# A change to a kernel

A Trainium2 kernel in Tile for eight cores. Each change is traced through the code before it is run; then its result is given, and at the end why.

## The inputs

From the reference program:

~~~python
kernel_name = 'mk_prb_d1_jaxref_r8_2c0a81'
_drawn_inputs = setup_float32
def setup_float32(seed: int=0):
    np.random.seed(seed)
    _w = jnp.asarray
    def _L0_attn_setup():
        import jax, jax.numpy as jnp
        import numpy as np
        B, L, DIM = (4, 512, 128)
        H, DQK, DV, DINNER, CHUNK = (16, 64, 64, 64, 64)
        BASE_LR, BASE_WD = (0.001, 0.9)
        key = jax.random.key(0)
        ks = jax.random.split(key, 9)
        def s(k, shape, scale):
            return jax.random.normal(k, shape, jnp.float32) * scale
        return {'x': jax.random.normal(ks[0], (B, L, DIM), jnp.float32), 'Wq': s(ks[1], (H * DQK, DIM), DIM ** (-0.5)), 'Wk': s(ks[2], (H * DQK, DIM), DIM ** (-0.5)), 'Wv': s(ks[3], (H * DV, DIM), DIM ** (-0.5)), 'Wlr': s(ks[4], (2 * H, DIM), DIM ** (-0.5)), 'Wbeta': s(ks[5], (2 * H, DIM), DIM ** (-0.5)), 'Wo': s(ks[6], (DIM, H * DV), (H * DV) ** (-0.5)), 'W_in_init': s(ks[7], (1, DINNER, H, DQK), DQK ** (-0.5)), 'W_out_init': s(ks[8], (1, DINNER, H, DV), DINNER ** (-0.5))}
    _L0_attn_in = _L0_attn_setup()
    def _L0_ffn_setup():
        import jax, jax.numpy as jnp
        import numpy as np
        TOP_P = 0.8
        B, T, H, F, E = (2, 256, 128, 512, 8)
        key = jax.random.key(0)
        k0, k1, k2, k3 = jax.random.split(key, 4)
        x = jax.random.normal(k0, (B, T, H), jnp.float32)
        Wr = jax.random.normal(k1, (H, E), jnp.float32) * 0.02
        br = jnp.zeros((E,), jnp.float32)
        W1 = jax.random.normal(k2, (E, H, F), jnp.float32) * 0.02
        b1 = jnp.zeros((E, F), jnp.float32)
        W2 = jax.random.normal(k3, (E, F, H), jnp.float32) * 0.02
        b2 = jnp.zeros((E, H), jnp.float32)
        return {'x': x, 'Wr': Wr, 'br': br, 'W1': W1, 'b1': b1, 'W2': W2, 'b2': b2}
    _L0_ffn_in = _L0_ffn_setup()
    _d = {'L0_attn_x': _L0_attn_in['x'], 'L0_attn_Wq': _L0_attn_in['Wq'], 'L0_attn_Wk': _L0_attn_in['Wk'], 'L0_attn_Wv': _L0_attn_in['Wv'], 'L0_attn_Wlr': _L0_attn_in['Wlr'], 'L0_attn_Wbeta': _L0_attn_in['Wbeta'], 'L0_attn_Wo': _L0_attn_in['Wo'], 'L0_attn_W_in_init': _L0_attn_in['W_in_init'], 'L0_attn_W_out_init': _L0_attn_in['W_out_init'], 'L0_ffn_Wr': _L0_ffn_in['Wr'], 'L0_ffn_br': _L0_ffn_in['br'], 'L0_ffn_W1': _L0_ffn_in['W1'], 'L0_ffn_b1': _L0_ffn_in['b1'], 'L0_ffn_W2': _L0_ffn_in['W2'], 'L0_ffn_b2': _L0_ffn_in['b2']}
    _x0 = _d['L0_attn_x']
    _d['L0_attn_x'] = jax.random.normal(jax.random.fold_in(jax.random.key(0), 1), (8, 1024, 128), dtype=_x0.dtype)
    del _x0
    return _d
def setup_float32(seed=0):
    import zlib
    import numpy as np
    out = dict(_drawn_inputs(seed))
    spreads = {'L0_ffn_br': (0.0, 0.382), 'L0_ffn_b1': (0.0, 0.8), 'L0_ffn_b2': (0.0, 0.267)}
    factors = {'L0_attn_Wq': 8.0,
     'L0_attn_Wk': 8.0,
     'L0_attn_Wv': 8.0,
     'L0_attn_Wlr': 8.0,
     'L0_attn_Wbeta': 8.0,
     'L0_attn_Wo': 8.0,
     'L0_attn_W_in_init': 8.0,
     'L0_attn_W_out_init': 8.0,
     'L0_ffn_W1': 2.801,
     'L0_ffn_Wr': 2.851}
    for name, (base, spread) in spreads.items():
        noise = np.random.default_rng([zlib.crc32(name.encode()), seed]).standard_normal(out[name].shape)
        drawn = base * np.exp(spread * noise) if base else spread * noise
        out[name] = jnp.asarray(drawn.astype(out[name].dtype))
    for name, factor in factors.items():
        out[name] = (out[name] * factor).astype(out[name].dtype)
    return out
def setup_inputs():
    return {k: jnp.asarray(v).astype(jnp.bfloat16) for k, v in setup_float32(0).items()}
~~~

## The kernel

This version passes the check below.

~~~python
from concourse import mybir
import concourse.bass as bass
F32 = mybir.dt.float32
BF = mybir.dt.bfloat16
FH = mybir.dt.float16
ALU = mybir.AluOpType
ACT = mybir.ActivationFunctionType
AX = mybir.AxisListType
NT = 8
NCH = 16
NE = 8
def input_shard_spec():
    return {"L0_attn_x": (("core_a", "core_b", "hbm"), None, None)}
def kernel(tc, ins, outs):
    nc = tc.nc
    out = outs[0]
    V, S, G, T = nc.vector, nc.scalar, nc.gpsimd, nc.tensor
    x_d = ins["L0_attn_x"]
    def bc(ap, n):
        sh = list(ap.shape) + [n]
        return ap.unsqueeze(len(ap.shape)).to_broadcast(sh)
    from contextlib import ExitStack
    with ExitStack() as st:
        ep = st.enter_context
        cst = ep(tc.sbuf_pool(name="cst", bufs=1))
        wk = ep(tc.sbuf_pool(name="wk", bufs=2))
        wk3 = ep(tc.sbuf_pool(name="wk3", bufs=2))
        early = ExitStack()
        tmp = early.enter_context(tc.sbuf_pool(name="tmp", bufs=1))
        pz = ep(tc.psum_pool(name="pz", bufs=1))
        po = ep(tc.psum_pool(name="po", bufs=1))
        py = ep(tc.psum_pool(name="py", bufs=1))
        pf = ep(tc.psum_pool(name="pf", bufs=2))
        dr = ep(tc.tile_pool(name="dr", bufs=1, space=bass.MemoryType.DRAM))
        def grp(gi):
            return pz.tile([128, 2, 512], F32, name=f"fl{gi}", offset=gi * 4096)
        def side(gi, w):
            return pz.tile([128, 8, 64], F32, name=f"z{w}{gi}", offset=gi * 4096 + w * 2048)
        rr = [0]
        def any_pair():
            rr[0] += 1
            return grp(rr[0] % 2)
        def pfb(shape):
            return pf.tile(shape, F32, name="pf_t", tag="f")
        x_sb = cst.tile([128, NT, 128], BF, name="x_sb")
        for h in range(2):
            nc.sync.dma_start(out=x_sb[:, h * 4:(h + 1) * 4, :],
                              in_=x_d[0, h * 512:(h + 1) * 512].rearrange("(t p) d -> p t d", p=128))
        wT = {nm: cst.tile([128, 1024], BF, name=nm + "T") for nm in ("Wk", "Wq", "Wv")}
        def load_t(nm):
            nc.sync.dma_start_transpose(out=wT[nm][:], in_=ins["L0_attn_" + nm][:, :])
        wlb = cst.tile([64, 128], BF, name="wlb")
        nc.scalar.dma_start(out=wlb[0:32, :], in_=ins["L0_attn_Wlr"][:, :])
        nc.scalar.dma_start(out=wlb[32:64, :], in_=ins["L0_attn_Wbeta"][:, :])
        wrhs = cst.tile([128, 72], BF, name="wrhs")
        nc.scalar.dma_start(out=wrhs[:, 64:72], in_=ins["L0_ffn_Wr"][:, :])
        br_b = cst.tile([128, NE], BF, name="br_b")
        nc.scalar.dma_start(out=br_b[:], in_=ins["L0_ffn_br"][:].unsqueeze(0).to_broadcast([128, NE]))
        b1r = cst.tile([NE, 512], BF, name="b1r")
        nc.scalar.dma_start(out=b1r[:], in_=ins["L0_ffn_b1"][:, :])
        b2 = cst.tile([NE, 128], BF, name="b2")
        nc.scalar.dma_start(out=b2[:], in_=ins["L0_ffn_b2"][:, :])
        load_t("Wk")
        win0 = tmp.tile([64, 1024], BF, name="win0")
        nc.sync.dma_start(out=win0[:], in_=ins["L0_attn_W_in_init"][0].rearrange("a h d -> a (h d)"))
        wout0 = tmp.tile([64, 1024], BF, name="wout0")
        nc.sync.dma_start(out=wout0[:], in_=ins["L0_attn_W_out_init"][0].rearrange("a h d -> a (h d)"))
        load_t("Wv")
        load_t("Wq")
        w1 = cst.tile([128, NE, 512], BF, name="w1")
        nc.sync.dma_start(out=w1[:], in_=ins["L0_ffn_W1"].rearrange("e h f -> h e f"))
        w2 = cst.tile([128, NE, 4, 128], BF, name="w2")
        nc.sync.dma_start(out=w2[:], in_=ins["L0_ffn_W2"].rearrange("e (p t) h -> p e t h", t=4))
        woT = cst.tile([128, 8, 128], BF, name="woT")
        nc.sync.dma_start_transpose(out=woT[:], in_=ins["L0_attn_Wo"][:, :])
        ET = mybir.EngineType
        ep(tc.manual_schedule(engines={ET.PE, ET.DVE, ET.Activation, ET.Pool}))
        def misc(shape):
            rr[0] += 1
            return py.tile(shape, F32, name="y_t", tag="y") if rr[0] % 2 else po.tile(shape, F32, name="o_t", tag="ob")
        ident = cst.tile([128, 128], BF, name="ident")
        idf = cst.tile([128, 128], F32, name="idf")
        V.memset(idf[:], 1.0)
        G.affine_select(out=idf[:], in_=idf[:], compare_op=ALU.is_equal, fill=0.0, base=0,
                        pattern=[[-1, 128]], channel_multiplier=1)
        nhalf = cst.tile([128, NT], F32, name="nhalf")
        G.memset(nhalf[:], -0.5)
        ones64 = cst.tile([128, 128], BF, name="ones64")
        V.memset(ones64[:], 1.0 / 64.0)
        cmat = cst.tile([128, 128], BF, name="cmat")
        V.memset(cmat[:], -1.0 / 128.0)
        sel = cst.tile([NE, NE, 128], BF, name="sel")
        V.memset(sel[:], 1.0 / 128.0)
        ltri = cst.tile([128, NE, NE], F32, name="ltri")
        V.memset(ltri[:], 1.0)
        V.tensor_copy(out=ident[:], in_=idf[:])
        wup = misc([128, 512])
        def warm(n, w=512):
            for _ in range(n):
                T.matmul(wup[:, 0:w], lhsT=ones64[:], rhs=ones64[:, 0:1].to_broadcast([128, w]), start=True, stop=True)
        warm(8)
        id2 = cst.tile([128, 64], BF, name="id2")
        V.tensor_copy(out=id2[0:64, :], in_=idf[0:64, 0:64])
        V.tensor_copy(out=id2[64:128, :], in_=idf[64:128, 64:128])
        V.tensor_tensor(out=cmat[:], in0=cmat[:], in1=ident[:], op=ALU.add)
        st6 = cst.tile([128, NT, 6], F32, name="st6")
        mv = cst.tile([128, NT, 2], F32, name="mv")
        rstd = cst.tile([128, NT], F32, name="rstd")
        veps = cst.tile([128, NT], F32, name="veps")
        xn = cst.tile([128, NT, 128], FH, name="xn")
        xnT = cst.tile([128, 1024], FH, name="xnT")
        def stats(h):
            hs = slice(h * 4, h * 4 + 4)
            for t in range(h * 4, h * 4 + 4):
                V.bn_stats(out=st6[:, t, :], in_=x_sb[:, t, :])
            for t in range(h * 4, h * 4 + 4):
                V.bn_aggr(out=mv[:, t, :], in_=st6[:, t, :])
            V.tensor_scalar(out=veps[:, hs], in0=mv[:, hs, 1], scalar1=1e-5, scalar2=None, op0=ALU.add)
            G.tensor_tensor(out=rstd[:, hs], in0=veps[:, hs], in1=nhalf[:, hs], op=ALU.pow)
        def norm(h):
            ps = pfb([128, 512])
            for t in range(h * 4, h * 4 + 4):
                V.tensor_scalar(out=xn[:, t, :], in0=x_sb[:, t, :], scalar1=mv[:, t, 0:1], scalar2=rstd[:, t:t + 1],
                                op0=ALU.subtract, op1=ALU.mult)
                T.matmul(ps[:, (t % 4) * 128:(t % 4 + 1) * 128], lhsT=xn[:, t, :], rhs=ident[:], start=(t % 4 == 0),
                         stop=(t % 4 == 3), skip_group_check=True)
                warm(1, 256)
            S.activation(out=xnT[:, h * 512:(h + 1) * 512], in_=ps[:], func=ACT.Copy)
        ps = misc([128, 64])
        T.matmul(ps[:], lhsT=wlb[:], rhs=ident[0:64, 0:64], start=True, stop=True)
        stats(0)
        stats(1)
        V.tensor_copy(out=wrhs[:, 0:64], in_=ps[:])
        norm(0)
        norm(1)
        G.affine_select(out=sel[:], in_=sel[:], compare_op=ALU.is_equal, fill=0.0, base=0, pattern=[[-1, NE], [0, 128]],
                        channel_multiplier=1)
        G.affine_select(out=ltri[:], in_=ltri[:], compare_op=ALU.is_ge, fill=0.0, base=0, pattern=[[1, NE], [-1, NE]],
                        channel_multiplier=0)
        th = cst.tile([128, NT, 64], BF, name="th")
        lg = cst.tile([128, NT, NE], F32, name="lg")
        pss = []
        for h in range(2):
            ps = misc([128, 4, 128])
            pss.append(ps)
            for i in range(4):
                t = h * 4 + i
                T.matmul(ps[:, i, 0:72], lhsT=xnT[:, t * 128:(t + 1) * 128], rhs=wrhs[:], start=(i == 0), stop=(i == 3),
                         skip_group_check=True)
            V.tensor_tensor(out=lg[:, h * 4:h * 4 + 4, :], in0=ps[:, :, 64:72],
                            in1=br_b[:].unsqueeze(1).to_broadcast([128, 4, NE]), op=ALU.add)
        mx = cst.tile([128, NT], F32, name="mx")
        V.tensor_reduce(out=mx[:], in_=lg[:], axis=AX.X, op=ALU.max, negate=True)
        V.tensor_tensor(out=lg[:], in0=lg[:], in1=bc(mx[:], NE), op=ALU.add)
        for h in range(2):
            S.activation(out=th[:, h * 4:h * 4 + 4, :], in_=pss[h][:, :, 0:64], func=ACT.Tanh, scale=0.5)
        pr = cst.tile([128, NT, NE], F32, name="pr")
        S.activation(out=pr[:], in_=lg[:], func=ACT.Exp)
        qT = cst.tile([128, NCH, 8, 64], FH, name="qT")
        kT = cst.tile([128, NCH, 8, 64], FH, name="kT")
        vT = cst.tile([128, NCH, 8, 64], BF, name="vT")
        kN = cst.tile([128, NCH, 4, 128], FH, name="kN")
        vN = cst.tile([128, NCH, 4, 128], BF, name="vN")
        def silu_pair(nm, dst, h, jj):
            ps = any_pair()
            for i in range(2):
                j = jj * 2 + i
                T.matmul(ps[:, i, :], lhsT=wT[nm][:, j * 128:(j + 1) * 128], rhs=xnT[:, h * 512:(h + 1) * 512],
                         start=True, stop=True)
            S.activation(out=dst[:, h * 8:h * 8 + 8, jj * 2:jj * 2 + 2, :].rearrange("p c j n -> p j c n"),
                         in_=ps[:].rearrange("p j (c n) -> p j c n", n=64), func=ACT.Silu)
        def v_one(h, j):
            ps = pfb([128, 512])
            T.matmul(ps[:], lhsT=wT["Wv"][:, j * 128:(j + 1) * 128], rhs=xnT[:, h * 512:(h + 1) * 512], start=True, stop=True)
            V.tensor_copy(out=vT[:, h * 8:h * 8 + 8, j, :], in_=ps[:].rearrange("p (c n) -> p c n", n=64))
        def flip_dma(dst, src, c):
            nc.sync.dma_start_transpose(out=dst[:, c:c + 2].rearrange("p c a f -> p (c a) f"),
                                        in_=src[:, c:c + 2].rearrange("p c j n -> p (c j n)"))
        wdA = cst.tile([128, NCH, 2, 8], F32, name="wdA")
        rtA = cst.tile([128, NCH, 2, 8], F32, name="rtA")
        def rates(ch):
            ps = misc([128, NT, 64])
            T.matmul(ps[:], lhsT=ones64[ch * 64:ch * 64 + 64, :], rhs=th[ch * 64:ch * 64 + 64, :, :], start=True, stop=True,
                     tile_position=(ch * 64, 0))
            for h2 in range(2):
                p_ = slice(h2 * 64, h2 * 64 + 64)
                V.tensor_scalar(out=wdA[p_].rearrange("p (t c) q j -> p c t (q j)", c=2)[:, ch],
                                in0=ps[p_, :, 32:64].rearrange("p t (k b) -> p b t k", b=2)[:, h2],
                                scalar1=0.45, scalar2=0.45, op0=ALU.mult, op1=ALU.add)
                V.tensor_scalar(out=rtA[p_].rearrange("p (t c) q j -> p c t (q j)", c=2)[:, ch],
                                in0=ps[p_, :, 0:32].rearrange("p t (k b) -> p b t k", b=2)[:, h2],
                                scalar1=-0.0005, scalar2=-0.0005, op0=ALU.mult, op1=ALU.add)
        state = [None, None]
        def init_state(gi):
            state[gi] = wk.tile([128, 2, 4, 64], FH, name=f"st{gi}")
            ps = misc([128, 2, 4, 64])
            for w_, src in enumerate((win0, wout0)):
                for jl in range(4):
                    j = gi * 4 + jl
                    T.matmul(ps[:, w_, jl, :], lhsT=src[:, j * 128:(j + 1) * 128], rhs=ident[0:64, 0:64],
                             start=(w_ == 0 and jl == 0), stop=(w_ == 1 and jl == 3), skip_group_check=True)
            V.tensor_copy(out=state[gi][:], in_=ps[:])
        gtm = tmp.tile([128, NT, NE, NE], F32, name="gtm")
        eqm = tmp.tile([128, NT, NE, NE], F32, name="eqm")
        sm = cst.tile([128, NT], F32, name="sm")
        cum = cst.tile([128, NT, NE], F32, name="cum")
        fst = cst.tile([128, NT, NE], F32, name="fst")
        gateb = cst.tile([128, NT, NE], FH, name="gateb")
        gT = cst.tile([NE, 1024], FH, name="gT")
        gd = dr.tile([NE, 1024], FH, name="gd")
        gx = {(h, e): cst.tile([128, 512], FH, name=f"gx{h}_{e}") for h in range(2) for e in range(NE)}
        def route_a():
            V.tensor_reduce(out=sm[:], in_=pr[:], axis=AX.X, op=ALU.add)
            V.reciprocal(out=sm[:], in_=sm[:])
            V.tensor_tensor(out=pr[:], in0=pr[:], in1=bc(sm[:], NE), op=ALU.mult)
            pe = bc(pr[:], NE)
            pj = pr[:].unsqueeze(2).to_broadcast([128, NT, NE, NE])
            V.tensor_tensor(out=gtm[:], in0=pj, in1=pe, op=ALU.is_gt)
            V.tensor_tensor(out=eqm[:], in0=pj, in1=pe, op=ALU.is_equal)
            G.tensor_tensor(out=eqm[:].rearrange("p t e j -> p t (e j)"), in0=eqm[:].rearrange("p t e j -> p t (e j)"),
                            in1=ltri[:].rearrange("p e j -> p (e j)").unsqueeze(1).to_broadcast([128, NT, NE * NE]), op=ALU.mult)
            G.tensor_tensor(out=gtm[:], in0=gtm[:], in1=eqm[:], op=ALU.add)
            G.tensor_tensor(out=gtm[:], in0=gtm[:], in1=pj, op=ALU.mult)
        def route_b():
            V.tensor_reduce(out=cum[:], in_=gtm[:], axis=AX.X, op=ALU.add)
            V.tensor_scalar(out=cum[:], in0=cum[:], scalar1=0.8, scalar2=None, op0=ALU.is_lt)
            V.tensor_scalar(out=fst[:], in0=pr[:], scalar1=0.8, scalar2=None, op0=ALU.is_ge)
            V.tensor_tensor(out=cum[:], in0=cum[:], in1=fst[:], op=ALU.max)
            V.tensor_tensor(out=gateb[:], in0=pr[:], in1=cum[:], op=ALU.mult)
        def route_c(h):
            hs = slice(h * 512, h * 512 + 512)
            ps = misc([NE, 512])
            for i in range(4):
                T.matmul(ps[:, i * 128:(i + 1) * 128], lhsT=gateb[:, h * 4 + i, :], rhs=ident[:], start=(i == 0), stop=(i == 3),
                         skip_group_check=True)
            V.tensor_copy(out=gT[:, hs], in_=ps[:])
            nc.sync.dma_start(out=gd[:, hs], in_=gT[:, hs])
        def route_d(h):
            hs = slice(h * 512, h * 512 + 512)
            for e in range(NE):
                nc.sync.dma_start(out=gx[h, e][:], in_=gd[e:e + 1, hs].to_broadcast([128, 512]))
        xn1 = cst.tile([128, 1024], FH, name="xn1")
        w1p = cst.tile([128, NE, 512], FH, name="w1p")
        def w1_prep(e, act=False):
            ps = (pfb if act else misc)([128, 512])
            T.matmul(ps[:], lhsT=cmat[:], rhs=w1[:, e, :], start=True, stop=False)
            T.matmul(ps[:], lhsT=sel[:, e, :], rhs=b1r[:], start=False, stop=True)
            if act:
                S.activation(out=w1p[:, e, :], in_=ps[:], func=ACT.Copy)
            else:
                V.tensor_copy(out=w1p[:, e, :], in_=ps[:])
        sp = [(nm, dst, h, jj) for h in range(2) for nm, dst in (("Wk", kT), ("Wq", qT)) for jj in range(4)]
        extra = {
            1: [lambda: rates(0), lambda: rates(1)],
            2: [route_a, lambda: init_state(0)],
            3: [lambda: v_one(0, 0), lambda: init_state(1)],
            4: [lambda: v_one(0, 1), lambda: w1_prep(0)],
            5: [lambda: v_one(0, 2), lambda: v_one(0, 3)],
            6: [lambda: v_one(0, 4), lambda: v_one(0, 5)],
            7: [lambda: v_one(0, 6)],
            8: [lambda: v_one(0, 7), lambda: w1_prep(1)],
            9: [route_b, lambda: v_one(1, 0)],
            10: [lambda: v_one(1, 1)],
            11: [lambda: route_c(0), lambda: route_c(1), lambda: v_one(1, 2)],
            12: [lambda: v_one(1, 3), lambda: v_one(1, 4)],
            13: [lambda: v_one(1, 5)],
            14: [lambda: v_one(1, 6), lambda: w1_prep(2)],
            15: [lambda: v_one(1, 7), lambda: w1_prep(3)]}
        for n in range(16):
            silu_pair(*sp[n])
            for f in extra.get(n, []):
                f()
            if n == 2:
                for h in range(2):
                    G.tensor_scalar(out=xn1[:, h * 512:h * 512 + 512], in0=xnT[:, h * 512:h * 512 + 512], scalar1=1.0, scalar2=None,
                                    op0=ALU.add)
            if n == 3:
                for c in range(0, 8, 2):
                    flip_dma(kN, kT, c)
            if n == 8:
                for c in range(0, 8, 2):
                    flip_dma(vN, vT, c)
            if n == 11:
                route_d(0)
                for c in range(8, 16, 2):
                    flip_dma(kN, kT, c)
        for c in range(8, 16, 2):
            flip_dma(vN, vT, c)
        route_d(1)
        early.close()
        mp = ep(tc.sbuf_pool(name="mp", bufs=1))
        acc = cst.tile([128, NT, 128], F32, name="acc")
        mine = cst.tile([128, NT, 128], BF, name="mine")
        att = cst.tile([128, NT, 128], F32, name="att")
        HV = (0, 64)
        ulist = [(h, e, f) for h in range(2) for e in range(NE) for f in range(4)]
        fh, fr = {}, {}
        Yt = [None]
        def ffn_g(h, e):
            hs = slice(h * 512, h * 512 + 512)
            V.tensor_tensor(out=gx[h, e][:], in0=gx[h, e][:], in1=xn1[:, hs], op=ALU.mult)
        def ffn_h(u):
            if u >= len(ulist):
                return
            h, e, f = ulist[u]
            ps = pfb([128, 512])
            T.matmul(ps[:], lhsT=w1p[:, e, :].rearrange("p (a t) -> p t a", t=4)[:, f, :], rhs=gx[h, e][:],
                     start=True, stop=True)
            fh[u] = ps
        def ffn_r(u):
            if u >= len(ulist):
                return
            ht = mp.tile([128, 512], BF, name="ht", bufs=5)
            S.activation(out=ht[:], in_=fh.pop(u)[:], func=ACT.Relu)
            fr[u] = ht
        def ffn_y(u):
            if u >= len(ulist):
                return
            h, e, f = ulist[u]
            ht = fr.pop(u)
            if e == 0 and f == 0:
                Yt[0] = py.tile([128, 4, 128], F32, name="Y", tag="y")
                for i in range(4):
                    t = h * 4 + i
                    T.matmul(Yt[0][:, i, :], lhsT=ident[:], rhs=x_sb[:, t, :], start=(i == 0), stop=False, skip_group_check=True)
                    T.matmul(Yt[0][:, i, :], lhsT=gT[:, t * 128:(t + 1) * 128], rhs=b2[:], start=False, stop=False, skip_group_check=True)
            last = e == NE - 1 and f == 3
            for i in range(4):
                T.matmul(Yt[0][:, i, :], lhsT=ht[:, i * 128:(i + 1) * 128], rhs=w2[:, e, f, :], start=False, stop=last,
                         skip_group_check=True)
            if last:
                V.tensor_copy(out=acc[:, h * 4:h * 4 + 4, :], in_=Yt[0][:])
        ots = {}
        ob = po.tile([128, 2, 4, 64], F32, name="ob", tag="ob")
        class Step:
            def __init__(s, i):
                s.c, s.g = i // 2, i % 2
                s.last = s.c == NCH - 1
                s.j0 = s.g * 4
                s.B0 = s.B1 = None
            def quads(s, dst, lhs, rhs, start0):
                for b in range(4):
                    for r0 in HV:
                        T.matmul(dst(r0, b), lhsT=lhs(r0, b), rhs=rhs(r0, b), start=(start0 and b == 0), stop=(not start0 or b == 3),
                                 tile_position=(r0, r0), skip_group_check=True)
            def decay(s):
                if s.last:
                    return
                s.tm = wk.tile([128, 2, 4, 64], FH, name=f"tm{s.g}")
                G.tensor_tensor(out=s.tm[:], in0=s.S2[:], in1=bc(wdA[:, s.c, :, s.j0:s.j0 + 4], 64), op=ALU.mult)
            def z_k(s):
                s.S2 = state[s.g]
                if s.last:
                    return
                s.B0 = side(s.g, 0)
                s.quads(lambda r, b: s.B0[r:r + 64, b, :], lambda r, b: s.S2[r:r + 64, 0, b, :],
                        lambda r, b: kT[r:r + 64, s.c, s.j0 + b, :], True)
            def a_v(s):
                if not s.last:
                    s.quads(lambda r, b: s.B0[r:r + 64, 4 + b, :], lambda r, b: s.S2[r:r + 64, 1, b, :],
                            lambda r, b: vT[r:r + 64, s.c, s.j0 + b, :], False)
            def z_q(s):
                s.B1 = side(s.g, 1)
                s.quads(lambda r, b: s.B1[r:r + 64, b, :], lambda r, b: s.S2[r:r + 64, 0, b, :],
                        lambda r, b: qT[r:r + 64, s.c, s.j0 + b, :], True)
            def wo_t(s):
                s.quads(lambda r, b: s.B1[r:r + 64, 4 + b, :], lambda r, b: s.S2[r:r + 64, 1, b, :],
                        lambda r, b: id2[r:r + 64, :], False)
            def mx(s, w):
                if w == 0 and s.last:
                    return
                if w == 0:
                    s.nm, s.E, s.SM, s.R = [None] * 2, [None] * 2, [None] * 2, [None] * 2
                elif s.last:
                    s.nm, s.E, s.SM, s.R = [None] * 2, [None] * 2, [None] * 2, [None] * 2
                w //= 4
                s.nm[w] = wk.tile([128, 4], BF, name=f"nm{w}{s.g}")
                V.tensor_reduce(out=s.nm[w][:], in_=(s.B0, s.B1)[w][:, 0:4, :], axis=AX.X, op=ALU.max, negate=True)
            def neg(s, w):
                if w == 0 and s.last:
                    return
                w //= 4
                for r0 in HV:
                    T.matmul((s.B0, s.B1)[w][r0:r0 + 64, 0:4, :], lhsT=id2[r0:r0 + 64, :], rhs=bc(s.nm[w][r0:r0 + 64, :], 64), start=False,
                             stop=True, tile_position=(r0, r0), skip_group_check=True)
            def ex(s, w):
                if w == 0 and s.last:
                    return
                w //= 4
                s.E[w] = wk.tile([128, 4, 64], BF, name=f"E{w}{s.g}", bufs=2 + w)
                S.activation(out=s.E[w][:], in_=(s.B0, s.B1)[w][:, 0:4, :], func=ACT.Exp)
            def sums(s, w):
                if w == 0 and s.last:
                    return
                w //= 4
                s.SM[w] = wk.tile([128, 4], F32, name=f"SM{w}{s.g}")
                V.tensor_reduce(out=s.SM[w][:], in_=s.E[w][:], axis=AX.X, op=ALU.add, negate=True)
            def rec(s, w):
                if w == 0 and s.last:
                    return
                w //= 4
                s.R[w] = wk.tile([128, 4], BF, name=f"R{w}{s.g}")
                with nc.allow_low_precision("softmax weights are stored in bf16"):
                    V.reciprocal(out=s.R[w][:], in_=s.SM[w][:])
            def tu(s):
                if s.last:
                    return
                s.Tu = wk.tile([128, 4, 64], BF, name=f"Tu{s.g}")
                V.tensor_tensor(out=s.Tu[:], in0=s.E[0][:], in1=s.B0[:, 4:8, :], op=ALU.mult)
            def rl(s):
                if s.last:
                    return
                s.RL = wk.tile([128, 2, 4], F32, name=f"RL{s.g}")
                G.tensor_tensor(out=s.RL[:], in0=rtA[:, s.c, :, s.j0:s.j0 + 4],
                                in1=s.R[0][:].unsqueeze(1).to_broadcast([128, 2, 4]), op=ALU.mult)
            def dg(s):
                if s.last:
                    return
                s.DG = wk.tile([128, 2, 4, 64], BF, name=f"DG{s.g}")
                G.tensor_tensor(out=s.DG[:].rearrange("p a b n -> p (a b) n"), in0=id2[:].unsqueeze(1).to_broadcast([128, 8, 64]),
                                in1=bc(s.RL[:].rearrange("p a b -> p (a b)"), 64), op=ALU.mult)
            def center(s):
                if s.last:
                    return
                s.quads(lambda r, b: s.B0[r:r + 64, 4 + b, :], lambda r, b: s.R[0][r:r + 64, b:b + 1].to_broadcast([64, 64]),
                        lambda r, b: s.Tu[r:r + 64, b, :], False)
            def tc_(s):
                if s.last:
                    return
                s.Tc = wk.tile([128, 4, 64], BF, name=f"Tc{s.g}")
                V.tensor_tensor(out=s.Tc[:], in0=s.E[0][:], in1=s.B0[:, 4:8, :], op=ALU.mult)
            def wo_e(s):
                s.WO = wk.tile([128, 4, 64], BF, name=f"WO{s.g}")
                S.activation(out=s.WO[:], in_=s.B1[:, 4:8, :], func=ACT.Copy)
            def flips(s):
                if s.last:
                    return
                s.FL = grp(s.g)
                for kind in range(2):
                    for ppl in range(2):
                        for be in range(2):
                            for al in range(2):
                                b, a0, b0 = ppl * 2 + be, al * 64, be * 64
                                T.matmul(s.FL[b0:b0 + 64, al, kind * 128 + ppl * 64:kind * 128 + ppl * 64 + 64],
                                         lhsT=(s.E[0] if kind == 0 else s.Tc)[a0:a0 + 64, b, :], rhs=s.DG[a0:a0 + 64, 1 - kind, b, :],
                                         start=(kind == 0 and ppl == 0), stop=True, tile_position=(a0, b0), skip_group_check=True)
            def flip_e(s):
                if s.last:
                    return
                s.FN = wk.tile([128, 2, 256], BF, name=f"FN{s.g}")
                S.activation(out=s.FN[:], in_=s.FL[:, :, 0:256], func=ACT.Copy)
            def grad(s):
                if s.last:
                    return
                for kind in range(2):
                    src = kN if kind == 0 else vN
                    f0 = 128 - kind * 128
                    for ppl in range(2):
                        for be in range(2):
                            for al in range(2):
                                a0, b0 = al * 64, be * 64
                                c0 = 256 + kind * 128 + ppl * 64
                                T.matmul(s.FL[a0:a0 + 64, be, c0:c0 + 64],
                                         lhsT=src[b0:b0 + 64, s.c, s.g * 2 + ppl, a0:a0 + 64],
                                         rhs=s.FN[b0:b0 + 64, al, f0 + ppl * 64:f0 + ppl * 64 + 64],
                                         start=False, stop=True, tile_position=(b0, a0), skip_group_check=True)
            def upd(s):
                if s.last:
                    return
                s.nS = wk.tile([128, 2, 4, 64], FH, name=f"st{s.g}")
                state[s.g] = s.nS
                V.tensor_tensor(out=s.nS[:].rearrange("p w (a b) d -> p (w a) b d", a=2),
                                in0=s.tm[:].rearrange("p w (a b) d -> p (w a) b d", a=2),
                                in1=s.FL[:, :, 256:512].rearrange("p b (a d) -> p a b d", a=4), op=ALU.add)
            def pq(s):
                s.Pq = wk.tile([128, 4, 64], BF, name=f"Pq{s.g}")
                G.tensor_tensor(out=s.Pq[:], in0=s.E[1][:], in1=bc(s.R[1][:], 64), op=ALU.mult)
            def o_mm(s):
                s.o = ob[:, s.g]
                for b in range(4):
                    for r0 in HV:
                        T.matmul(s.o[r0:r0 + 64, b, :], lhsT=s.WO[r0:r0 + 64, b, :], rhs=s.Pq[r0:r0 + 64, b, :],
                                 start=True, stop=True, tile_position=(r0, r0), skip_group_check=True)
            def o_e(s):
                if s.c % 2 == 0 and s.g == 0:
                    ots[s.c // 2] = wk.tile([128, 8, 128], BF, name="oT")
                S.activation(out=ots[s.c // 2][:, s.j0:s.j0 + 4, (s.c % 2) * 64:(s.c % 2) * 64 + 64], in_=s.o, func=ACT.Copy, scale=-1.0)
            def proj(s):
                if s.c % 2 == 0 or s.g == 0:
                    return
                t = s.c // 2
                ps = pfb([128, 128])
                for j in range(8):
                    T.matmul(ps[:], lhsT=ots[t][:, j, :], rhs=woT[:, j, :], start=(j == 0), stop=(j == 7))
                V.tensor_copy(out=att[:, t, :], in_=ps[:])
        ORDER = [('ce', 1), ('u', 2), ('rl', 1), ('rc4', 2), ('zk', 0), ('tc', 1), ('av', 0), ('dg', 1), ('zq', 0),
                 ('fl', 1), ('gx', 2), ('mx0', 0), ('tm', 0), ('pq', 2), ('r1', 1), ('wot', 0), ('om', 3), ('r2', 1),
                 ('ng0', 0), ('h1', 0), ('sm4', 1), ('y2', 2), ('mx4', 0), ('ng4', 0), ('fe', 1), ('gr', 1), ('ex0', 0),
                 ('sm0', 0), ('y1', 1), ('ex4', 0), ('oe', 3), ('ot', 3), ('h2', 0), ('we', 0), ('rc0', 0), ('tu', 0)]
        table = dict(
            zk=Step.z_k, av=Step.a_v, zq=Step.z_q, wot=Step.wo_t, mx0=lambda s: s.mx(0), mx4=lambda s: s.mx(4),
            ng0=lambda s: s.neg(0), ng4=lambda s: s.neg(4), ex0=lambda s: s.ex(0), ex4=lambda s: s.ex(4),
            sm0=lambda s: s.sums(0), sm4=lambda s: s.sums(4), rc0=lambda s: s.rec(0), rc4=lambda s: s.rec(4),
            tu=Step.tu, rl=Step.rl, dg=Step.dg, ce=Step.center, tc=Step.tc_, tm=Step.decay, we=Step.wo_e, pq=Step.pq,
            om=Step.o_mm, oe=Step.o_e, ot=Step.proj,
            fl=Step.flips, fe=Step.flip_e, gr=Step.grad, u=Step.upd)
        NH = 2 * NCH
        F0 = 2
        plan = {F0 + k: [2 * k, 2 * k + 1] for k in range(len(ulist) // 2)}
        fop = dict(h=ffn_h, r=ffn_r, y=ffn_y)
        ffn_g(0, 0)
        steps = [Step(i) for i in range(NH)]
        for i in range(NH + F0 + 4):
            for op, lag in ORDER:
                k = i - lag
                if op == "gx":
                    if i < F0:
                        w1_prep(4 + 2 * i, True)
                        w1_prep(5 + 2 * i, True)
                    for u in plan.get(i, []):
                        if u % 4 == 0 and u + 4 < len(ulist):
                            ffn_g(*ulist[u + 4][:2])
                elif op[0] in "hry" and op[1] in "12":
                    us = plan.get(k, [])
                    w = int(op[1]) - 1
                    for u in (us[0:1] if w == 0 else us[1:]):
                        fop[op[0]](u)
                elif 0 <= k < NH:
                    table[op](steps[k])
        for hh in range(2):
            V.tensor_tensor(out=mine[:, hh * 4:hh * 4 + 4], in0=att[:, hh * 4:hh * 4 + 4], in1=acc[:, hh * 4:hh * 4 + 4], op=ALU.add)
            every = mp.tile([128, 8, 512], BF, name="every")
            with tc.collective(replica_groups=[list(range(8))], shared_outs=[every[:]], sems=1) as cc:
                (recv,) = cc.sems
                cc.remote_dma_broadcast_einops(every[:], mine[:, hh * 4:hh * 4 + 4].rearrange("p t d -> p (t d)"), remote_sem=recv, repeat="R p f -> S p R f")
                cc.wait_inc(recv, 16, acquire=[every[:]])
            for r in range(8):
                nc.sync.dma_start(out=out[r, hh * 512:(hh + 1) * 512].rearrange("(t p) d -> p t d", p=128), in_=every[:, r].rearrange("p (t d) -> p t d", t=4))
~~~

## The check

Each version is built for the chip and then run in the instruction-level simulator with its race detector on. The run must end, and the outputs must be finite and agree with the reference within bounds. A version can fail by a data race, a semaphore race, a deadlock, NaN or inf, wrong values, a read of memory that it has not written, or a refusal by the build. The simulator fills memory that was never written with NaN and refuses most reads of bytes that still belong to an earlier tile. Tile gives a tile its slot at its first write; tiles of one tag take their slots in the order in which the code first writes them, while other ready work may be reordered; a deadlock over slots is found when the kernel is built.

## Change 1, to the kernel above

~~~diff
--- before.py
+++ after.py
@@ -94,8 +94,8 @@
         ltri = cst.tile([128, NE, NE], F32, name="ltri")
         V.memset(ltri[:], 1.0)
         V.tensor_copy(out=ident[:], in_=idf[:])
-        wup = misc([128, 512])
         def warm(n, w=512):
+            wup = misc([128, 512])
             for _ in range(n):
                 T.matmul(wup[:, 0:w], lhsT=ones64[:], rhs=ones64[:, 0:1].to_broadcast([128, w]), start=True, stop=True)
         warm(8)
@@ -251,26 +251,26 @@
                 V.tensor_copy(out=w1p[:, e, :], in_=ps[:])
         sp = [(nm, dst, h, jj) for h in range(2) for nm, dst in (("Wk", kT), ("Wq", qT)) for jj in range(4)]
         extra = {
-            1: [lambda: rates(0), lambda: rates(1)],
-            2: [route_a, lambda: init_state(0)],
-            3: [lambda: v_one(0, 0), lambda: init_state(1)],
-            4: [lambda: v_one(0, 1), lambda: w1_prep(0)],
-            5: [lambda: v_one(0, 2), lambda: v_one(0, 3)],
-            6: [lambda: v_one(0, 4), lambda: v_one(0, 5)],
-            7: [lambda: v_one(0, 6)],
-            8: [lambda: v_one(0, 7), lambda: w1_prep(1)],
-            9: [route_b, lambda: v_one(1, 0)],
+            1: [lambda: init_state(0), lambda: init_state(1), lambda: v_one(0, 0), lambda: v_one(0, 1), lambda: warm(2)],
+            2: [lambda: rates(0)],
+            3: [lambda: rates(1), route_a],
+            4: [lambda: v_one(0, 2)],
+            5: [lambda: v_one(0, 3)],
+            6: [lambda: v_one(0, 4)],
+            7: [lambda: v_one(0, 5)],
+            8: [lambda: v_one(0, 6), lambda: v_one(0, 7)],
+            9: [lambda: v_one(1, 0), route_b],
             10: [lambda: v_one(1, 1)],
-            11: [lambda: route_c(0), lambda: route_c(1), lambda: v_one(1, 2)],
-            12: [lambda: v_one(1, 3), lambda: v_one(1, 4)],
-            13: [lambda: v_one(1, 5)],
-            14: [lambda: v_one(1, 6), lambda: w1_prep(2)],
-            15: [lambda: v_one(1, 7), lambda: w1_prep(3)]}
+            11: [lambda: v_one(1, 2)],
+            12: [lambda: v_one(1, 3), lambda: route_c(0), lambda: route_c(1)],
+            13: [lambda: v_one(1, 4)],
+            14: [lambda: v_one(1, 5), lambda: v_one(1, 6)],
+            15: [lambda: v_one(1, 7), lambda: w1_prep(0), lambda: w1_prep(1)]}
         for n in range(16):
             silu_pair(*sp[n])
             for f in extra.get(n, []):
                 f()
-            if n == 2:
+            if n == 3:
                 for h in range(2):
                     G.tensor_scalar(out=xn1[:, h * 512:h * 512 + 512], in0=xnT[:, h * 512:h * 512 + 512], scalar1=1.0, scalar2=None,
                                     op0=ALU.add)
@@ -280,7 +280,7 @@
             if n == 8:
                 for c in range(0, 8, 2):
                     flip_dma(vN, vT, c)
-            if n == 11:
+            if n == 12:
                 route_d(0)
                 for c in range(8, 16, 2):
                     flip_dma(kN, kT, c)
@@ -513,10 +513,10 @@
         for i in range(NH + F0 + 4):
             for op, lag in ORDER:
                 k = i - lag
+                if op == "h1":
+                    for e in {0: (2, 3), 1: (4, 5), 4: (6,), 8: (7,)}.get(i, ()):
+                        w1_prep(e, True)
                 if op == "gx":
-                    if i < F0:
-                        w1_prep(4 + 2 * i, True)
-                        w1_prep(5 + 2 * i, True)
                     for u in plan.get(i, []):
                         if u % 4 == 0 and u + 4 < len(ulist):
                             ffn_g(*ulist[u + 4][:2])
~~~

### Trace

1. The hunks, in the diff's order.
 - Hunk 1: `wup = misc([128, 512])` moves inside `warm`, so every call takes a new one-bank tile, alternating between `py` tag "y" and `po` tag "ob" (each bufs=1), and advances `rr`.
 - Hunk 2: the `extra` table is rearranged: `init_state`, `rates`, `route_*`, `v_one`, `w1_prep`, plus `warm(2)`. The `xn1` block moves from n == 2 to n == 3.
 - Hunk 3: `route_d(0)` and the second half of the kN flips move from n == 11 to n == 12.
 - Hunk 4: `w1_prep(e, True)` for e = 2..7 moves from "gx" at i = 0, 1 to "h1" at i = 0, 1, 4, 8. It uses `pf` tag "f", bufs=2.

2. `warm` and the misc slots. An odd `rr` picks `py`, an even one `po`. Values now: `warm(8)` 1 (y); the wlb `ps` 2 (ob); the eight calls in `norm` 3 to 10, alternating y and ob; `pss[0]` 11 (y), `pss[1]` 12 (ob). Could a warm tile wait on a slot whose holder is released only later in the code? Call 4 wants "ob" from the wlb `ps`, whose only reader is `V.tensor_copy(out=wrhs[:, 0:64], in_=ps[:])`. That copy stands before `norm(0)` on DVE and needs only the wlb matmul, which is earlier on PE. Every other warm tile has only its own matmuls as accessors, so it is released after them. No cycle.

3. Does a warm tile get read while unwritten? `warm(1, 256)` writes columns 0:256 and nothing reads any column of it. A later tile in that bank begins with start=True: `pss` with `start=(i == 0)`. As the Trainium skill's PSUM page has it, that first matmul clears the written-bits over the whole bank in the quadrants written, and the later matmuls without it overwrite where bits are clear. The `pss` output has 128 partitions, so all four quadrants are cleared. Stale warm data are not accumulated, and reads cover only columns 0:72 of each block, which were written.

4. `pss` tiles against the moved `init_state`. After 12: silu n=0 takes 13 (grp 1), n=1 takes 14 (grp 0), `init_state(0)` 15 (y), `init_state(1)` 16 (ob), `warm(2)` 17 (y). Tile 15 waits for the last readers of `pss[0]`: the lg add on DVE and the Tanh on ACT. On ACT the Tanh stands before Exp and both silus; it needs the `pss` matmuls and, reading the same bank, the lg add on DVE, all earlier in the code. Tile 17 waits for the DVE copy into `state[0]`, already issued. So PE waits only on earlier work.

5. Parity of `any_pair`. n=2 takes 18 (grp 0), `rates(0)` 19 (y); n=3 takes 20 (grp 0), `rates(1)` 21 (y); n=4 takes 22 (grp 0), then n=5..12 take 23..30; `route_c` 31 and 32; n=13..15 take 33, 34, 35; `w1_prep(0)` 36 (ob), `w1_prep(1)` 37 (y). Groups 0, 0, 0, 0 follow one another at n = 1..4. Is that a conflict? Each fl0 tile has one slot, freed by the Silu activation that `silu_pair` issues directly after its matmuls, so the next pair merely waits. It costs overlap only.

6. Producers before consumers in the prologue.
 - `v_one(0, j)`: j = 0, 1 at n=1, then 2, 3, 4, 5 at n = 4..7, and 6, 7 at n=8. All eight precede the vN flips of chunks 0..7, which follow the extras of n=8.
 - `v_one(1, j)`: 0 at 9, 1 at 10, 2 at 11, 3 at 12, 4 at 13, 5 and 6 at 14, 7 at 15. The flips of chunks 8..15 follow the loop. The count is 16, none lost.
 - kT for h=1 comes from n = 8..11, and its flips are at n == 12. For h=0, n = 0..3 and flips at n == 3, unchanged.
 - `route_a` at 3, `route_b` at 9, `route_c(0)`, `route_c(1)` at 12, then `route_d(0)` after the extras of 12: pr, gtm, gateb, gT and gd are each written before they are read. `route_d(1)` stays after the loop.
 - `xn1` at n == 3 is written on Pool behind `route_a`'s Pool ops; its first reader is `ffn_g(0, 0)`, after the prologue.
 - `rates` at 2 and 3 precede `decay` and `rl`; `init_state` precedes `Step.z_k`.
 `win0`, `wout0`, `gtm`, `eqm` keep all their uses before `early.close()`.

7. Transposing DMAs. The skill's DMA page warns that two transposing streams from different issuers corrupt each other. Every `flip_dma` and `load_t` here goes through `nc.sync`, one stream, so the shift to n == 12 adds no second stream.

8. w1p arrival. `plan[2 + k] = [2k, 2k+1]` and u gives e = (u // 4) % 8. First use of e=0 is u=0 at i=2; e=1 is u=4 at i=4; e=2 is u=8 at i=6; e=4 is u=16 at i=10; e=6 is u=24 at i=14; e=7 is u=28 at i=16. Preps: e=0, 1 in the prologue at n=15; 2, 3 at i=0; 4, 5 at i=1; 6 at i=4; 7 at i=8. Together 0..7, each once and each ahead of its matmul. The h=1 units, u ≥ 32, reuse the same slices. No NaN from an unwritten slice.

9. Does the branch still work? `if op == "h1":` is a separate `if`, and afterwards the chain `if op == "gx" ... elif op[0] in "hry"` still sends "h1" to `ffn_h`. The preps precede `ffn_h` of that iteration.

10. `pf` slots, two, with preps now amid FFN units. At i=4 the tiles in flight are `ffn_h` of i=3 (u=2 and u=3). Their Relus are 'r1' and 'r2' with lag 1, which stand in ORDER before 'h1' of i=4. So both slots' last readers are already issued on ACT when prep 6 is reached, and the prep's own ACT copy follows at once. Then u=4 ('h1') and u=5 ('h2') take slots; 'ot' at i=4 has k=1, c=0, so no proj tile.
 At i=8: u=10 and u=11 of i=7 are drained by r1 and r2 of i=8; prep 7 behaves alike. 'ot' has k=5, c=2, even, so no proj.
 A projection comes at k = 3, 7, ..., that is i = 6, 10, 14; none shares an iteration with a prep. At i = 0 and 1 there are no units, and the two preps each time are drained by ACT in order.

11. Cross-engine cycle through the new ACT copy? PE at i=4: ..., ng0, prep, h1, y2, ng4, gr. ACT: r1, r2, w1p copy, fe, ex0. The copy waits on prep; prep waits on r1 or r2, which need only PE matmuls of i=3. 'fe' needs 'fl', earlier on PE; 'gr' needs 'fe', earlier on ACT. Every wait points to an earlier line, so no loop closes.

12. Main-loop banks. `ob` (po) is first written at 'om', long after tile 36's DVE copy; `Y` (py) after tile 37's. No misc call remains in the main loop, since `w1_prep(..., True)` uses `pfb` and `warm` is not called there. So the long-lived `ob` cannot block a misc tile. No tile is enlarged, no new SBUF tile appears, and PSUM keeps 4+1+1+2 banks.

13. Weighing. Values are unchanged arithmetic, moved in time. The riskiest new accesses are the preps at i = 4 and 8 in the two `pf` slots, closed by r1 and r2 standing before h1 in ORDER, and the per-call warm tiles, closed by the wrhs copy preceding `norm(0)`. No failure was found; the version should pass.

Verdict before the run: it passes the check (chance of passing: 95 in 100).

### Result

The version passed the check.

## Why change 1 passed

A near version deadlocked:

~~~text
concourse.bass_interp.DeadlockException: Deadlock detected!
Tile y_t_241 (needed by I-242, InstMatmult from kernel.py::148) is waiting for a slot of tag 'y' of pool 'py' (bufs=1); all of that tag's slots are held by y_t_167.
If the tiles on a line above must be live at the same time, raise bufs= for their tag or give some of them another tag.
Core 0, ins I-243, InstMatmult from kernel.py::148 deadlocked waiting for instruction I-242, InstMatmult from kernel.py::148 to start in instruction I-243
Core 0, ins I-244, InstMatmult from kernel.py::148 deadlocked waiting for instruction I-242, InstMatmult from kernel.py::148 to start in instruction I-244
[cut]
~~~

From that version to this one:

~~~diff
--- before.py
+++ after.py
@@ -95,6 +95,6 @@
         V.memset(ltri[:], 1.0)
         V.tensor_copy(out=ident[:], in_=idf[:])
-        wup = misc([128, 512])
         def warm(n, w=512):
+            wup = misc([128, 512])
             for _ in range(n):
                 T.matmul(wup[:, 0:w], lhsT=ones64[:], rhs=ones64[:, 0:1].to_broadcast([128, w]), start=True, stop=True)
~~~

The fragile place is `lambda: warm(2)` in entry 1 of `extra`. It puts a use of a `warm` tile after the two `pss` tiles, while tag "y" of `py` has one slot. The line that keeps it right is `wup = misc([128, 512])` inside `warm`: each call gets its own tile, whose only accessors are that call's matmuls.

The near version lacks only that move. There the single `wup` takes `rr` = 1 and tag "y", the wlb `ps` takes 2 and "ob", `norm` takes none, and `pss[0]` takes 3, so "y" again. `wup` cannot be released before `warm(2)`. PE runs in the code's order under `tc.manual_schedule`, so the first `pss[0]` matmul stands ahead of `warm(2)` and waits for the slot that `warm(2)` must free. The message fits: `y_t_241` waits on tag 'y' of pool 'py' (bufs=1), all of it held by `y_t_167`; line 148, counted from the diff's line 95, is the `T.matmul` into the `pss` tiles, so `y_t_241` is `pss[0]`, and the only earlier tile of that tag is `wup`.

In the earlier passing kernel the last `warm` use was in `norm(1)`, before `pss[0]`, which protected the shared tile. The rule comes from the message and the code: with one slot in the tag, the holder's accessors on an engine that runs in the code's order must precede the next holder's first write on that engine.

On a chip. No chip run of this version is shown, and a pass in the simulator leaves that open.

The trace in hindsight. Steps 2 and 4 decided it: per-call tiles have "only its own matmuls as accessors", and the recount of `rr` gives `pss` 11 and 12, `init_state` 15 and 16, `warm(2)` 17. One statement is false and decides nothing: step 1 has `w1_prep` for e = 2..7 moving from "gx", but only e = 4..7 stood there; e = 2 and 3 came from entries 14 and 15 of `extra`, where their copy ran on DVE. The `w1_prep` counts also hold: e = 6 is first used at i = 14, e = 7 at i = 16, and no projection shares an iteration with a prep. The pass settles the doubts on tag and `pf` slots for the build and simulator. The trace did not say that the shared `wup` would deadlock with `warm(2)`. No step rested on a left-out line.

To carry over. When a new call of a helper is placed later in an in-order PE stream, check whether the PSUM tile it writes was allocated outside the helper: with bufs=1, that late use keeps the slot from the tiles of the same tag written in between.
